# A change to a kernel

A Trainium2 kernel in Tile. Each change is traced through the code before it is run; then its result is given, and at the end why.

## The kernel

This version passes the check below.

~~~python
from contextlib import ExitStack
import concourse.bass as bass
import concourse.tile as tile
from concourse import mybir
from concourse.masks import make_identity
from concourse._compat import with_exitstack
F32 = mybir.dt.float32
AF = mybir.ActivationFunctionType
ALU = mybir.AluOpType
AX = mybir.AxisListType
PSUM = bass.MemoryType.PSUM
P = 128
EPS = 1e-5
@with_exitstack
def kernel_body(
    ctx: ExitStack,
    tc: tile.TileContext,
    x: bass.AP,
    ctx_in: bass.AP,
    g_xattn: bass.AP,
    g_ffn: bass.AP,
    ln_gamma: bass.AP,
    ln_beta: bass.AP,
    w_q: bass.AP,
    w_kv: bass.AP,
    w_out: bass.AP,
    b_out: bass.AP,
    gate: bass.AP,
    gate_w: bass.AP,
    gate_b: bass.AP,
    expert_w: bass.AP,
    expert_b: bass.AP,
    out: bass.AP,
):
    nc = tc.nc
    B, S, D = x.shape
    SK = ctx_in.shape[1]
    INNER = w_q.shape[1]
    DH = 64
    H = INNER // DH
    NPAIR = H // 2
    NC = D // P
    NE = expert_w.shape[0]
    NG = gate_w.shape[0]
    KM = 64
    SL = 16
    KR = SK - KM
    assert 0 < KR < SL and NPAIR * P == INNER and NPAIR == 8
    MAIN = H * KM
    REST = H * SL
    COLS = MAIN + REST
    NKC = COLS // P
    ONE = MAIN + KR
    ONE_PAIR = 0
    TPB = S // P
    NT = B * TPB
    SCALE = DH ** -0.5
    xf = x.flatten_outer_dims().rearrange("(t p) d -> t p d", p=P)
    of = out.flatten_outer_dims().rearrange("(t p) d -> t p d", p=P)
    const = ctx.enter_context(tc.tile_pool(name="const", bufs=1))
    ps_s = ctx.enter_context(tc.tile_pool(name="ps_s", bufs=1, space=PSUM))
    ps_t = ctx.enter_context(tc.tile_pool(name="ps_t", bufs=2, space=PSUM))
    ps_m = ctx.enter_context(tc.tile_pool(name="ps_m", bufs=3, space=PSUM))
    def tr_tile(name):
        return ps_t.tile([P, 4, P], F32, tag="tr", name=name)
    def mm_tile(name):
        return ps_m.tile([P, 512], F32, tag="mm", name=name)
    ident = const.tile([P, P], F32, name="ident")
    make_identity(nc, ident)
    eps_t = const.tile([P, 1], F32, name="eps_t")
    nc.gpsimd.memset(eps_t, EPS)
    revidx = const.tile([P, NG], F32, name="revidx")
    for e in range(NG):
        nc.gpsimd.memset(revidx[:, e : e + 1], float(NG - e))
    onehot = const.tile([P, 2 * SL], F32, name="onehot")
    nc.gpsimd.memset(onehot, 0.0)
    nc.gpsimd.memset(onehot[0:1, KR : KR + 1], 1.0)
    attn = const.tile([P, COLS], F32, name="attn")
    nc.gpsimd.memset(attn[:, MAIN:], 0.0)
    nc.gpsimd.memset(attn[:, ONE : ONE + 1], 1.0)
    blk = const.tile([P, NPAIR, P + 2 * SL], F32, name="blk")
    nc.gpsimd.memset(blk, 0.0)
    gam = const.tile([P, NC], F32, name="gam")
    bet = const.tile([P, NC], F32, name="bet")
    gates = const.tile([P, 3], F32, name="gates")
    gbias = const.tile([P, NG], F32, name="gbias")
    bout = const.tile([P, D], F32, name="bout")
    nc.gpsimd.memset(bout, 0.0)
    ebias = const.tile([NE, D], F32, name="ebias")
    gwT = const.tile([P, NC, NG], F32, name="gwT")
    nc.gpsimd.dma_start(gam, ln_gamma.rearrange("(c p) -> p c", p=P))
    nc.gpsimd.dma_start(bet, ln_beta.rearrange("(c p) -> p c", p=P))
    for n, g in enumerate((g_xattn, gate, g_ffn)):
        nc.gpsimd.dma_start(gates[:, n : n + 1], g.partition_broadcast(P))
    nc.gpsimd.dma_start(gbias, gate_b.partition_broadcast(P))
    nc.gpsimd.dma_start(bout[0:1, :], b_out.unsqueeze(0))
    nc.gpsimd.dma_start(ebias, expert_b)
    tg = const.tile([P, 3], F32, name="tg")
    nc.scalar.activation(tg, gates, AF.Tanh)
    gx = const.tile([P, 1], F32, name="gx")
    nc.vector.tensor_mul(gx, tg[:, 0:1], tg[:, 1:2])
    gf = tg[:, 2:3]
    kT = const.tile([P, NPAIR, B * SK], F32, name="kT")
    vT = const.tile([P, NPAIR, B * SK], F32, name="vT")
    wqT = const.tile([P, NPAIR, D], F32, name="wqT")
    wout = const.tile([P, NPAIR, D], F32, name="wout")
    we = [const.tile([P, NC, D], F32, name=f"we{e}") for e in range(NE)]
    m_sb = const.tile([P, NC, COLS], F32, name="m_sb")
    vw = const.tile([P, NKC, D], F32, name="vw")
    with tc.tile_pool(name="setup", bufs=1) as sp, tc.tile_pool(name="wstream", bufs=4) as wsp:
        cn = sp.tile([SK, B, D], F32, name="cn")
        nc.sync.dma_start(cn, ctx_in.rearrange("b k d -> k b d"))
        cT = sp.tile([P, NC, B * SK], F32, name="cT")
        for c in range(NC):
            ptr = tr_tile(f"ctr{c}")
            for b in range(B):
                nc.tensor.transpose(
                    ptr[:, b, :SK], cn[:, b, c * P : (c + 1) * P], ident[:SK, :SK]
                )
            nc.vector.tensor_copy(
                cT[:, c, :].rearrange("p (b k) -> p b k", b=B), ptr[:, :, :SK]
            )
        for s in range(INNER // P):
            w = wsp.tile([P, NC, 2 * P], F32, tag="ws", name=f"wkv{s}")
            nc.sync.dma_start(
                w, w_kv[:, s * 2 * P : (s + 1) * 2 * P].rearrange("(c p) n -> p c n", p=P)
            )
            for half in range(2):
                j = 2 * s + half
                pk = mm_tile(f"pkv{j}")
                for c in range(NC):
                    nc.tensor.matmul(
                        pk[:, : B * SK],
                        w[:, c, half * P : (half + 1) * P],
                        cT[:, c, :],
                        start=(c == 0),
                        stop=(c == NC - 1),
                    )
                dst = kT[:, j, :] if j < NPAIR else vT[:, j - NPAIR, :]
                if half:
                    nc.vector.tensor_copy(dst, pk[:, : B * SK])
                else:
                    nc.scalar.copy(dst, pk[:, : B * SK])
        for c in range(NC):
            w = wsp.tile([P, INNER], F32, tag="ws", name=f"wq{c}")
            nc.sync.dma_start(w, w_q[c * P : (c + 1) * P, :])
            for g in range(NPAIR // 4):
                ptr = tr_tile(f"qtr{c}_{g}")
                for jj in range(4):
                    j = 4 * g + jj
                    nc.tensor.transpose(ptr[:, jj, :], w[:, j * P : (j + 1) * P], ident)
                nc.vector.tensor_copy(
                    wqT[:, 4 * g : 4 * g + 4, c * P : (c + 1) * P], ptr
                )
        nc.sync.dma_start(wout, w_out.rearrange("(j p) n -> p j n", p=P))
        gwn = sp.tile([NG, D], F32, name="gwn")
        nc.gpsimd.dma_start(gwn, gate_w)
        ptr = tr_tile("gtr")
        for c in range(NC):
            nc.tensor.transpose(
                ptr[:, c, :NG], gwn[:, c * P : (c + 1) * P], ident[:NG, :NG]
            )
        nc.vector.tensor_copy(gwT, ptr[:, :, :NG])
    work = ctx.enter_context(tc.tile_pool(name="work", bufs=2))
    small = ctx.enter_context(tc.tile_pool(name="small", bufs=3))
    def fill_blk(b, src):
        k0 = b * SK
        for hh in range(2):
            r = slice(hh * DH, (hh + 1) * DH)
            nc.gpsimd.tensor_copy(
                blk[r, :, hh * KM : (hh + 1) * KM], src[r, :, k0 : k0 + KM]
            )
            nc.gpsimd.tensor_copy(
                blk[r, :, P + hh * SL : P + hh * SL + KR], src[r, :, k0 + KM : k0 + SK]
            )
    def build_m(b):
        fill_blk(b, kT)
        for c in range(NC):
            cs = slice(c * P, (c + 1) * P)
            for q in range(2):
                pm = mm_tile(f"pm{b}_{c}_{q}")
                for jj in range(4):
                    j = 4 * q + jj
                    nc.tensor.matmul(
                        pm[:, jj * P : (jj + 1) * P],
                        wqT[:, j, cs],
                        blk[:, j, :P],
                        start=True,
                        stop=True,
                    )
                nc.scalar.copy(m_sb[:, c, q * 512 : (q + 1) * 512], pm)
            pm = mm_tile(f"pm{b}_{c}_r")
            for j in range(NPAIR):
                nc.tensor.matmul(
                    pm[:, j * 2 * SL : (j + 1) * 2 * SL],
                    wqT[:, j, cs],
                    blk[:, j, P:],
                    start=True,
                    stop=True,
                )
            nc.scalar.copy(m_sb[:, c, MAIN:], pm[:, :REST])
    def build_vw(b):
        fill_blk(b, vT)
        for j in range(NPAIR):
            pv = mm_tile(f"pv{b}_{j}")
            nc.tensor.matmul(pv, blk[:, j, :P], wout[:, j, :], start=True, stop=True)
            nc.scalar.copy(vw[:, j, :], pv)
        for q in range(2):
            pv = mm_tile(f"pvr{b}_{q}")
            for jj in range(4):
                j = 4 * q + jj
                with_bias = j == ONE_PAIR
                rows = pv[jj * 2 * SL : (jj + 1) * 2 * SL, :]
                nc.tensor.matmul(
                    rows, blk[:, j, P:], wout[:, j, :], start=True, stop=not with_bias
                )
                if with_bias:
                    nc.tensor.matmul(rows, onehot, bout, start=False, stop=True)
            nc.scalar.copy(vw[:, NPAIR + q, :], pv)
    def layernorm(dst, src, name):
        st = small.tile([P, 6], F32, tag="st", name=f"st_{name}")
        nc.vector.bn_stats(st, src)
        mv = small.tile([P, 2], F32, tag="mv", name=f"mv_{name}")
        nc.vector.bn_aggr(mv, st)
        sd = small.tile([P, 1], F32, tag="sd", name=f"sd_{name}")
        nc.scalar.activation(sd, mv[:, 1:2], AF.Sqrt, bias=eps_t)
        rs = small.tile([P, 1], F32, tag="rs", name=f"rs_{name}")
        nc.vector.reciprocal(rs, sd)
        nc.vector.tensor_scalar(dst, src, mv[:, 0:1], rs, ALU.subtract, ALU.mult)
    xs, xnTs, x1s, hTs, cws = {}, {}, {}, {}, {}
    def load_x(i):
        xt = work.tile([P, D], F32, tag="x", name=f"x_{i}", bufs=3)
        nc.sync.dma_start(xt, xf[i])
        xs[i] = xt
    def prep(i):
        y = work.tile([P, D], F32, tag="y", name=f"y_{i}", bufs=1)
        layernorm(y, xs[i], f"a{i}")
        layernorm(y, y, f"b{i}")
        ptr = tr_tile(f"xtr{i}")
        for c in range(NC):
            nc.tensor.transpose(ptr[:, c, :], y[:, c * P : (c + 1) * P], ident)
        xnT = work.tile([P, NC, P], F32, tag="xnT", name=f"xnT_{i}", bufs=1)
        for c in range(NC):
            nc.scalar.activation(
                xnT[:, c, :],
                ptr[:, c, :],
                AF.Identity,
                bias=bet[:, c : c + 1],
                scale=gam[:, c : c + 1],
            )
        xnTs[i] = xnT
    def heads(t, n0, n1, width):
        return t[:, n0:n1].rearrange("p (h k) -> p h k", k=width)
    def scores_softmax(i):
        xnT = xnTs.pop(i)
        sc = ps_s.tile([P, COLS], F32, tag="sc", name=f"sc_{i}")
        for n0 in range(0, COLS, 512):
            n1 = min(n0 + 512, COLS)
            for c in range(NC):
                nc.tensor.matmul(
                    sc[:, n0:n1],
                    xnT[:, c, :],
                    m_sb[:, c, n0:n1],
                    start=(c == 0),
                    stop=(c == NC - 1),
                )
        s_main, a_main = heads(sc, 0, MAIN, KM), heads(attn, 0, MAIN, KM)
        s_rest = heads(sc, MAIN, COLS, SL)[:, :, :KR]
        a_rest = heads(attn, MAIN, COLS, SL)[:, :, :KR]
        mx = small.tile([P, H], F32, tag="mx", name=f"mx_{i}")
        mr = small.tile([P, H], F32, tag="mr", name=f"mr_{i}")
        nc.vector.tensor_reduce(mx, s_main, AX.X, ALU.max)
        nc.vector.tensor_reduce(mr, s_rest, AX.X, ALU.max)
        nc.vector.tensor_tensor(mx, mx, mr, ALU.max)
        for a, s, w in ((a_main, s_main, KM), (a_rest, s_rest, KR)):
            nc.vector.tensor_tensor(
                a, s, mx.unsqueeze(2).to_broadcast([P, H, w]), ALU.subtract
            )
            nc.scalar.activation(a, a, AF.Exp, scale=SCALE)
        sm = small.tile([P, H], F32, tag="sm", name=f"sm_{i}")
        sr = small.tile([P, H], F32, tag="sr", name=f"sr_{i}")
        nc.vector.tensor_reduce(sm, a_main, AX.X, ALU.add)
        nc.vector.tensor_reduce(sr, a_rest, AX.X, ALU.add)
        nc.vector.tensor_tensor(sm, sm, sr, ALU.add)
        ri = small.tile([P, H], F32, tag="ri", name=f"ri_{i}")
        nc.vector.reciprocal(ri, sm)
        for a, w in ((a_main, KM), (a_rest, KR)):
            nc.vector.tensor_tensor(
                a, a, ri.unsqueeze(2).to_broadcast([P, H, w]), ALU.mult
            )
    def attend(i):
        aTs = []
        for k0 in range(0, NKC, 4):
            n = min(4, NKC - k0)
            ptr = tr_tile(f"atr{i}_{k0}")
            for k in range(n):
                nc.tensor.transpose(
                    ptr[:, k, :], attn[:, (k0 + k) * P : (k0 + k + 1) * P], ident
                )
            aT = work.tile([P, 4, P], F32, tag="aT", name=f"aT_{i}_{k0}", bufs=3)
            nc.scalar.copy(aT[:, :n, :], ptr[:, :n, :])
            aTs.append(aT)
        po = mm_tile(f"po{i}")
        for k in range(NKC):
            nc.tensor.matmul(
                po, aTs[k // 4][:, k % 4, :], vw[:, k, :], start=(k == 0), stop=(k == NKC - 1)
            )
        x1 = work.tile([P, D], F32, tag="x1", name=f"x1_{i}", bufs=3)
        nc.vector.scalar_tensor_tensor(x1, po, gx, xs.pop(i), ALU.mult, ALU.add)
        x1s[i] = x1
    def norm_h(i):
        h = work.tile([P, D], F32, tag="h", name=f"h_{i}", bufs=1)
        layernorm(h, x1s[i], f"h{i}")
        ptr = tr_tile(f"htr{i}")
        for c in range(NC):
            nc.tensor.transpose(ptr[:, c, :], h[:, c * P : (c + 1) * P], ident)
        hT = work.tile([P, NC, P], F32, tag="hT", name=f"hT_{i}")
        nc.scalar.copy(hT, ptr)
        hTs[i] = hT
    def route(i):
        hT = hTs[i]
        pg = mm_tile(f"pg{i}")
        for c in range(NC):
            nc.tensor.matmul(
                pg[:, :NG], hT[:, c, :], gwT[:, c, :], start=(c == 0), stop=(c == NC - 1)
            )
        def t10(tag):
            return small.tile([P, NG], F32, tag=tag, name=f"{tag}_{i}")
        def t1(tag):
            return small.tile([P, 1], F32, tag=tag, name=f"{tag}_{i}")
        lg, p, c1, c2, s1, p2 = (t10(t) for t in ("lg", "p", "c1", "c2", "s1", "p2"))
        nm, se, rse, m1, b1, m2, b2, dn, dz, rd = (
            t1(t) for t in ("nm", "se", "rse", "m1", "b1", "m2", "b2", "dn", "dz", "rd")
        )
        nc.vector.tensor_tensor(lg, pg[:, :NG], gbias, ALU.add)
        nc.vector.tensor_reduce(nm, lg, AX.X, ALU.max, negate=True)
        nc.scalar.activation(p, lg, AF.Exp, bias=nm)
        nc.vector.tensor_reduce(se, p, AX.X, ALU.add)
        nc.vector.reciprocal(rse, se)
        nc.vector.tensor_scalar(p, p, rse, None, ALU.mult)
        nc.vector.tensor_reduce(m1, p, AX.X, ALU.max)
        nc.vector.scalar_tensor_tensor(c1, p, m1, revidx, ALU.is_equal, ALU.mult)
        nc.vector.tensor_reduce(b1, c1, AX.X, ALU.max)
        nc.vector.tensor_scalar(s1, c1, b1, None, ALU.is_equal)
        nc.vector.scalar_tensor_tensor(p2, s1, -2.0, p, ALU.mult, ALU.add)
        nc.vector.tensor_reduce(m2, p2, AX.X, ALU.max)
        nc.vector.scalar_tensor_tensor(c2, p2, m2, revidx, ALU.is_equal, ALU.mult)
        nc.vector.tensor_reduce(b2, c2, AX.X, ALU.max)
        nc.vector.scalar_tensor_tensor(s1, c2, b2, s1, ALU.is_equal, ALU.add)
        cw = small.tile([P, NE], F32, tag="cw", name=f"cw_{i}")
        nc.vector.tensor_tensor(cw, s1[:, :NE], p[:, :NE], ALU.mult)
        nc.vector.tensor_reduce(dn, cw, AX.X, ALU.add)
        nc.vector.tensor_scalar(dz, dn, 0.0, None, ALU.is_le)
        nc.vector.tensor_tensor(dn, dn, dz, ALU.add)
        nc.vector.reciprocal(rd, dn)
        nc.vector.tensor_scalar(cw, cw, rd, gf, ALU.mult, ALU.mult)
        cws[i] = cw
    def expert_bias(i):
        ptr = tr_tile(f"wtr{i}")
        nc.tensor.transpose(ptr[:NE, 0, :], cws[i], ident)
        cwT = small.tile([NE, P], F32, tag="cwT", name=f"cwT_{i}")
        nc.scalar.copy(cwT, ptr[:NE, 0, :])
        pb = mm_tile(f"pb{i}")
        nc.tensor.matmul(pb, cwT, ebias, start=True, stop=True)
        nc.vector.tensor_tensor(x1s[i], pb, x1s[i], ALU.add)
    def experts(i, es):
        for e in es:
            pe = mm_tile(f"pe{i}_{e}")
            for c in range(NC):
                nc.tensor.matmul(
                    pe, hTs[i][:, c, :], we[e][:, c, :], start=(c == 0), stop=(c == NC - 1)
                )
            nc.vector.scalar_tensor_tensor(
                x1s[i], pe, cws[i][:, e : e + 1], x1s[i], ALU.mult, ALU.add
            )
    load_x(0)
    load_x(1)
    for e in range(NE):
        nc.scalar.dma_start(we[e], expert_w[e].rearrange("(c p) n -> p c n", p=P))
    prep(0)
    build_m(0)
    build_vw(0)
    for i in range(NT + 1):
        last = i % TPB == TPB - 1 and i < NT - 1
        if i + 2 < NT:
            load_x(i + 2)
        if i < NT:
            scores_softmax(i)
            if last:
                build_m(i // TPB + 1)
        if i > 0:
            expert_bias(i - 1)
            experts(i - 1, range(NE // 2))
        if i < NT:
            attend(i)
            if last:
                build_vw(i // TPB + 1)
        if i + 1 < NT:
            prep(i + 1)
        if i < NT:
            norm_h(i)
        if i > 0:
            experts(i - 1, range(NE // 2, NE))
            nc.sync.dma_start(of[i - 1], x1s.pop(i - 1))
            hTs.pop(i - 1), cws.pop(i - 1)
        if i < NT:
            route(i)
_INS = [
    'x', 'ctx_1024', 'g_xattn', 'g_ffn', 'L0_xattn_ln_gamma', 'L0_xattn_ln_beta',
    'L0_xattn_w_q', 'L0_xattn_w_kv', 'L0_xattn_w_out', 'L0_xattn_b_out', 'L0_xattn_gate',
    'L0_ffn_gate_w', 'L0_ffn_gate_b', 'L0_ffn_expert_w', 'L0_ffn_expert_b',
]
_OUTS = [((4, 2048, 512), 'float32')]
def kernel(**inputs):
    import numpy as _np
    import concourse.bacc as _bacc
    import concourse.tile as _tile
    from concourse import mybir as _mybir
    from concourse.bass_utils import run_bass_kernel_spmd as _run
    nc = _bacc.Bacc("TRN2", target_bir_lowering=False, num_devices=1)
    arrays, args = {}, []
    for name in _INS:
        a = _np.ascontiguousarray(inputs[name])
        arrays[f"in_{name}_dram"] = a
        args.append(nc.dram_tensor(f"in_{name}_dram", a.shape, _mybir.dt.from_np(a.dtype), kind="ExternalInput").ap())
    for i, (shape, dtype) in enumerate(_OUTS):
        dt = _mybir.dt.from_np(_np.dtype(dtype))
        args.append(nc.dram_tensor(f"out_{i}_dram", shape, dt, kind="ExternalOutput").ap())
    with _tile.TileContext(nc) as tc:
        kernel_body(tc, *args)
    r = _run(nc, [arrays], core_ids=[0])
    got = tuple(r.results[0][f"out_{i}_dram"] for i in range(len(_OUTS)))
    return got[0]
~~~

## The check

Each version is built for the chip and then run in the instruction-level simulator with its race detector on. The run must end, and the outputs must be finite and agree with the reference within bounds. A version can fail by a data race, a semaphore race, a deadlock, NaN or inf, wrong values, a read of memory that it has not written, or a refusal by the build. The simulator fills memory that was never written with NaN and refuses most reads of bytes that still belong to an earlier tile. Tile gives a tile its slot at its first write; tiles of one tag take their slots in the order in which the code first writes them, while other ready work may be reordered; a deadlock over slots is found when the kernel is built.

## Change 1, to the kernel above

~~~diff
--- before.py
+++ after.py
@@ -5,10 +5,14 @@
 from concourse.masks import make_identity
 from concourse._compat import with_exitstack
 F32 = mybir.dt.float32
+BF16 = mybir.dt.bfloat16
+I32 = mybir.dt.int32
+U32 = mybir.dt.uint32
 AF = mybir.ActivationFunctionType
 ALU = mybir.AluOpType
 AX = mybir.AxisListType
 PSUM = bass.MemoryType.PSUM
+ENG = mybir.EngineType
 P = 128
 EPS = 1e-5
 @with_exitstack
@@ -42,25 +46,30 @@
     NC = D // P
     NE = expert_w.shape[0]
     NG = gate_w.shape[0]
-    KM = 64
-    SL = 16
-    KR = SK - KM
-    assert 0 < KR < SL and NPAIR * P == INNER and NPAIR == 8
-    MAIN = H * KM
-    REST = H * SL
-    COLS = MAIN + REST
-    NKC = COLS // P
-    ONE = MAIN + KR
-    ONE_PAIR = 0
+    assert NPAIR * P == INNER and NPAIR == 8
+    W2 = 2 * SK
+    COLS = H * SK
+    NKC = -(-(COLS + 1) // P)
+    KLAST = COLS + 1 - (NKC - 1) * P
+    PADC = NKC * P
     TPB = S // P
     NT = B * TPB
+    T = NT * P
     SCALE = DH ** -0.5
+    ROW = 528
+    CAP = T
+    NROWS = NE * CAP
+    BIG = 4 * NROWS
+    NS = NT + NE
+    GAP = W2 + P
     xf = x.flatten_outer_dims().rearrange("(t p) d -> t p d", p=P)
-    of = out.flatten_outer_dims().rearrange("(t p) d -> t p d", p=P)
+    of = out.flatten_outer_dims()
+    oft = of.rearrange("(t p) d -> t p d", p=P)
     const = ctx.enter_context(tc.tile_pool(name="const", bufs=1))
     ps_s = ctx.enter_context(tc.tile_pool(name="ps_s", bufs=1, space=PSUM))
     ps_t = ctx.enter_context(tc.tile_pool(name="ps_t", bufs=2, space=PSUM))
     ps_m = ctx.enter_context(tc.tile_pool(name="ps_m", bufs=3, space=PSUM))
+    hb = [tc.dram_tile([NROWS, ROW], F32, name=f"hb{k}") for k in range(2)]
     def tr_tile(name):
         return ps_t.tile([P, 4, P], F32, tag="tr", name=name)
     def mm_tile(name):
@@ -69,24 +78,47 @@
     make_identity(nc, ident)
     eps_t = const.tile([P, 1], F32, name="eps_t")
     nc.gpsimd.memset(eps_t, EPS)
-    revidx = const.tile([P, NG], F32, name="revidx")
-    for e in range(NG):
-        nc.gpsimd.memset(revidx[:, e : e + 1], float(NG - e))
-    onehot = const.tile([P, 2 * SL], F32, name="onehot")
+    ones_b = const.tile([P, P], BF16, name="ones_b")
+    nc.gpsimd.memset(ones_b, 1.0)
+    upper = const.tile([P, P], BF16, name="upper")
+    nc.gpsimd.memset(upper, 1.0)
+    nc.gpsimd.affine_select(
+        upper, upper, pattern=[[1, P]], compare_op=ALU.is_gt, fill=0.0,
+        base=0, channel_multiplier=-1,
+    )
+    iota_e = const.tile([P, NG], F32, name="iota_e")
+    nc.gpsimd.iota(iota_e, [[1, NG]], base=0, channel_multiplier=0, allow_small_or_imprecise_dtypes=True)
+    rowoff = const.tile([P, 2, NG], F32, name="rowoff")
+    nc.gpsimd.memset(rowoff, float(BIG))
+    for k in range(2):
+        for e in range(NE):
+            nc.gpsimd.memset(rowoff[:, k, e : e + 1], float(e * CAP))
+    tokid = const.tile([P, NT], I32, name="tokid")
+    nc.gpsimd.iota(tokid, [[P, NT]], base=0, channel_multiplier=1)
+    onehot = const.tile([P, P], F32, name="onehot")
     nc.gpsimd.memset(onehot, 0.0)
-    nc.gpsimd.memset(onehot[0:1, KR : KR + 1], 1.0)
-    attn = const.tile([P, COLS], F32, name="attn")
-    nc.gpsimd.memset(attn[:, MAIN:], 0.0)
-    nc.gpsimd.memset(attn[:, ONE : ONE + 1], 1.0)
-    blk = const.tile([P, NPAIR, P + 2 * SL], F32, name="blk")
-    nc.gpsimd.memset(blk, 0.0)
+    nc.gpsimd.memset(onehot[0:1, KLAST - 1 : KLAST], 1.0)
+    attns = []
+    for n in range(2):
+        a = const.tile([P, COLS + 1], F32, name=f"attn{n}")
+        nc.gpsimd.memset(a[:, COLS:], 1.0)
+        attns.append(a)
+    rows = []
+    for n in range(4):
+        r = const.tile([P, ROW], F32, name=f"row{n}")
+        nc.gpsimd.memset(r[:, D:], 0.0)
+        rows.append(r)
+    blks = []
+    for n in range(2):
+        b = const.tile([P, NPAIR * GAP + P], F32, name=f"blk{n}")
+        nc.gpsimd.memset(b, 0.0)
+        blks.append(b)
     gam = const.tile([P, NC], F32, name="gam")
     bet = const.tile([P, NC], F32, name="bet")
     gates = const.tile([P, 3], F32, name="gates")
     gbias = const.tile([P, NG], F32, name="gbias")
     bout = const.tile([P, D], F32, name="bout")
     nc.gpsimd.memset(bout, 0.0)
-    ebias = const.tile([NE, D], F32, name="ebias")
     gwT = const.tile([P, NC, NG], F32, name="gwT")
     nc.gpsimd.dma_start(gam, ln_gamma.rearrange("(c p) -> p c", p=P))
     nc.gpsimd.dma_start(bet, ln_beta.rearrange("(c p) -> p c", p=P))
@@ -94,17 +126,23 @@
         nc.gpsimd.dma_start(gates[:, n : n + 1], g.partition_broadcast(P))
     nc.gpsimd.dma_start(gbias, gate_b.partition_broadcast(P))
     nc.gpsimd.dma_start(bout[0:1, :], b_out.unsqueeze(0))
-    nc.gpsimd.dma_start(ebias, expert_b)
     tg = const.tile([P, 3], F32, name="tg")
     nc.scalar.activation(tg, gates, AF.Tanh)
     gx = const.tile([P, 1], F32, name="gx")
     nc.vector.tensor_mul(gx, tg[:, 0:1], tg[:, 1:2])
     gf = tg[:, 2:3]
-    kT = const.tile([P, NPAIR, B * SK], F32, name="kT")
-    vT = const.tile([P, NPAIR, B * SK], F32, name="vT")
-    wqT = const.tile([P, NPAIR, D], F32, name="wqT")
-    wout = const.tile([P, NPAIR, D], F32, name="wout")
-    we = [const.tile([P, NC, D], F32, name=f"we{e}") for e in range(NE)]
+    big = const.tile([P, NE * NC * D], F32, name="big")
+    we = big.rearrange("p (e c d) -> p e c d", e=NE, c=NC)
+    o = 0
+    wqT = big[:, o : o + NPAIR * D].rearrange("p (j d) -> p j d", j=NPAIR)
+    o += NPAIR * D
+    wout = big[:, o : o + NPAIR * D].rearrange("p (j d) -> p j d", j=NPAIR)
+    o += NPAIR * D
+    kT = big[:, o : o + NPAIR * B * SK].rearrange("p (j k) -> p j k", j=NPAIR)
+    o += NPAIR * B * SK
+    vT = big[:, o : o + NPAIR * B * SK].rearrange("p (j k) -> p j k", j=NPAIR)
+    o += NPAIR * B * SK
+    assert o <= NE * NC * D
     m_sb = const.tile([P, NC, COLS], F32, name="m_sb")
     vw = const.tile([P, NKC, D], F32, name="vw")
     with tc.tile_pool(name="setup", bufs=1) as sp, tc.tile_pool(name="wstream", bufs=4) as wsp:
@@ -163,60 +201,47 @@
         nc.vector.tensor_copy(gwT, ptr[:, :, :NG])
     work = ctx.enter_context(tc.tile_pool(name="work", bufs=2))
     small = ctx.enter_context(tc.tile_pool(name="small", bufs=3))
-    def fill_blk(b, src):
-        k0 = b * SK
+    def fill_blk(blk, b, src):
+        v = blk[:, : NPAIR * GAP].rearrange("p (j g) -> p j g", j=NPAIR)
         for hh in range(2):
             r = slice(hh * DH, (hh + 1) * DH)
             nc.gpsimd.tensor_copy(
-                blk[r, :, hh * KM : (hh + 1) * KM], src[r, :, k0 : k0 + KM]
-            )
-            nc.gpsimd.tensor_copy(
-                blk[r, :, P + hh * SL : P + hh * SL + KR], src[r, :, k0 + KM : k0 + SK]
+                v[r, :, P + hh * SK : P + (hh + 1) * SK], src[r, :, b * SK : (b + 1) * SK]
             )
     def build_m(b):
-        fill_blk(b, kT)
-        for c in range(NC):
-            cs = slice(c * P, (c + 1) * P)
-            for q in range(2):
-                pm = mm_tile(f"pm{b}_{c}_{q}")
-                for jj in range(4):
-                    j = 4 * q + jj
+        blk = blks[0]
+        fill_blk(blk, b, kT)
+        for j0, j1 in ((0, 3), (3, 6), (6, 8)):
+            for c in range(NC):
+                pm = mm_tile(f"pm{b}_{c}_{j0}")
+                for j in range(j0, j1):
                     nc.tensor.matmul(
-                        pm[:, jj * P : (jj + 1) * P],
-                        wqT[:, j, cs],
-                        blk[:, j, :P],
+                        pm[:, (j - j0) * W2 : (j - j0 + 1) * W2],
+                        wqT[:, j, c * P : (c + 1) * P],
+                        blk[:, j * GAP + P : (j + 1) * GAP],
                         start=True,
                         stop=True,
                     )
-                nc.scalar.copy(m_sb[:, c, q * 512 : (q + 1) * 512], pm)
-            pm = mm_tile(f"pm{b}_{c}_r")
-            for j in range(NPAIR):
+                nc.scalar.copy(m_sb[:, c, j0 * W2 : j1 * W2], pm[:, : (j1 - j0) * W2])
+    def build_vw(b):
+        blk = blks[1]
+        fill_blk(blk, b, vT)
+        for k in range(NKC):
+            js = [j for j in range(NPAIR) if j * W2 < (k + 1) * P and (j + 1) * W2 > k * P]
+            last = k == NKC - 1
+            pv = mm_tile(f"pv{b}_{k}")
+            for n, j in enumerate(js):
+                a = j * GAP + P + k * P - j * W2
                 nc.tensor.matmul(
-                    pm[:, j * 2 * SL : (j + 1) * 2 * SL],
-                    wqT[:, j, cs],
-                    blk[:, j, P:],
-                    start=True,
-                    stop=True,
+                    pv,
+                    blk[:, a : a + P],
+                    wout[:, j, :],
+                    start=(n == 0),
+                    stop=(n == len(js) - 1 and not last),
                 )
-            nc.scalar.copy(m_sb[:, c, MAIN:], pm[:, :REST])
-    def build_vw(b):
-        fill_blk(b, vT)
-        for j in range(NPAIR):
-            pv = mm_tile(f"pv{b}_{j}")
-            nc.tensor.matmul(pv, blk[:, j, :P], wout[:, j, :], start=True, stop=True)
-            nc.scalar.copy(vw[:, j, :], pv)
-        for q in range(2):
-            pv = mm_tile(f"pvr{b}_{q}")
-            for jj in range(4):
-                j = 4 * q + jj
-                with_bias = j == ONE_PAIR
-                rows = pv[jj * 2 * SL : (jj + 1) * 2 * SL, :]
-                nc.tensor.matmul(
-                    rows, blk[:, j, P:], wout[:, j, :], start=True, stop=not with_bias
-                )
-                if with_bias:
-                    nc.tensor.matmul(rows, onehot, bout, start=False, stop=True)
-            nc.scalar.copy(vw[:, NPAIR + q, :], pv)
+            if last:
+                nc.tensor.matmul(pv, onehot, bout, start=False, stop=True)
+            nc.scalar.copy(vw[:, k, :], pv)
     def layernorm(dst, src, name):
         st = small.tile([P, 6], F32, tag="st", name=f"st_{name}")
         nc.vector.bn_stats(st, src)
@@ -227,19 +252,19 @@
         rs = small.tile([P, 1], F32, tag="rs", name=f"rs_{name}")
         nc.vector.reciprocal(rs, sd)
         nc.vector.tensor_scalar(dst, src, mv[:, 0:1], rs, ALU.subtract, ALU.mult)
-    xs, xnTs, x1s, hTs, cws = {}, {}, {}, {}, {}
+    xs, xnTs, x1s, hrs, masks = {}, {}, {}, {}, {}
     def load_x(i):
-        xt = work.tile([P, D], F32, tag="x", name=f"x_{i}", bufs=3)
+        xt = work.tile([P, D], F32, tag="x", name=f"x_{i}", bufs=4)
         nc.sync.dma_start(xt, xf[i])
         xs[i] = xt
     def prep(i):
-        y = work.tile([P, D], F32, tag="y", name=f"y_{i}", bufs=1)
+        y = work.tile([P, D], F32, tag="y", name=f"y_{i}", bufs=2)
         layernorm(y, xs[i], f"a{i}")
         layernorm(y, y, f"b{i}")
         ptr = tr_tile(f"xtr{i}")
         for c in range(NC):
             nc.tensor.transpose(ptr[:, c, :], y[:, c * P : (c + 1) * P], ident)
-        xnT = work.tile([P, NC, P], F32, tag="xnT", name=f"xnT_{i}", bufs=1)
+        xnT = work.tile([P, NC, P], F32, tag="xnT", name=f"xnT_{i}", bufs=2)
         for c in range(NC):
             nc.scalar.activation(
                 xnT[:, c, :],
@@ -249,8 +274,8 @@
                 scale=gam[:, c : c + 1],
             )
         xnTs[i] = xnT
-    def heads(t, n0, n1, width):
-        return t[:, n0:n1].rearrange("p (h k) -> p h k", k=width)
+    def heads(t):
+        return t[:, :COLS].rearrange("p (h k) -> p h k", k=SK)
     def scores_softmax(i):
         xnT = xnTs.pop(i)
         sc = ps_s.tile([P, COLS], F32, tag="sc", name=f"sc_{i}")
@@ -264,147 +289,315 @@
                     start=(c == 0),
                     stop=(c == NC - 1),
                 )
-        s_main, a_main = heads(sc, 0, MAIN, KM), heads(attn, 0, MAIN, KM)
-        s_rest = heads(sc, MAIN, COLS, SL)[:, :, :KR]
-        a_rest = heads(attn, MAIN, COLS, SL)[:, :, :KR]
+        attn = attns[i % 2]
+        s, a = heads(sc), heads(attn)
         mx = small.tile([P, H], F32, tag="mx", name=f"mx_{i}")
-        mr = small.tile([P, H], F32, tag="mr", name=f"mr_{i}")
-        nc.vector.tensor_reduce(mx, s_main, AX.X, ALU.max)
-        nc.vector.tensor_reduce(mr, s_rest, AX.X, ALU.max)
-        nc.vector.tensor_tensor(mx, mx, mr, ALU.max)
-        for a, s, w in ((a_main, s_main, KM), (a_rest, s_rest, KR)):
-            nc.vector.tensor_tensor(
-                a, s, mx.unsqueeze(2).to_broadcast([P, H, w]), ALU.subtract
-            )
-            nc.scalar.activation(a, a, AF.Exp, scale=SCALE)
+        nc.vector.tensor_reduce(mx, s, AX.X, ALU.max)
+        nc.vector.tensor_tensor(
+            a, s, mx.unsqueeze(2).to_broadcast([P, H, SK]), ALU.subtract
+        )
+        nc.scalar.activation(attn[:, :COLS], attn[:, :COLS], AF.Exp, scale=SCALE)
         sm = small.tile([P, H], F32, tag="sm", name=f"sm_{i}")
-        sr = small.tile([P, H], F32, tag="sr", name=f"sr_{i}")
-        nc.vector.tensor_reduce(sm, a_main, AX.X, ALU.add)
-        nc.vector.tensor_reduce(sr, a_rest, AX.X, ALU.add)
-        nc.vector.tensor_tensor(sm, sm, sr, ALU.add)
+        nc.vector.tensor_reduce(sm, a, AX.X, ALU.add)
         ri = small.tile([P, H], F32, tag="ri", name=f"ri_{i}")
         nc.vector.reciprocal(ri, sm)
-        for a, w in ((a_main, KM), (a_rest, KR)):
-            nc.vector.tensor_tensor(
-                a, a, ri.unsqueeze(2).to_broadcast([P, H, w]), ALU.mult
-            )
+        nc.vector.tensor_tensor(
+            a, a, ri.unsqueeze(2).to_broadcast([P, H, SK]), ALU.mult
+        )
     def attend(i):
+        attn = attns[i % 2]
         aTs = []
         for k0 in range(0, NKC, 4):
             n = min(4, NKC - k0)
             ptr = tr_tile(f"atr{i}_{k0}")
-            for k in range(n):
-                nc.tensor.transpose(
-                    ptr[:, k, :], attn[:, (k0 + k) * P : (k0 + k + 1) * P], ident
-                )
             aT = work.tile([P, 4, P], F32, tag="aT", name=f"aT_{i}_{k0}", bufs=3)
-            nc.scalar.copy(aT[:, :n, :], ptr[:, :n, :])
+            for k in range(k0, k0 + n):
+                m = KLAST if k == NKC - 1 else P
+                nc.tensor.transpose(ptr[:m, k - k0, :], attn[:, k * P : k * P + m], ident)
+            full = n if k0 + n < NKC else n - 1
+            nc.scalar.copy(aT[:, :full, :], ptr[:, :full, :])
+            if full < n:
+                nc.scalar.copy(aT[:KLAST, full, :], ptr[:KLAST, full, :])
             aTs.append(aT)
         po = mm_tile(f"po{i}")
         for k in range(NKC):
+            m = KLAST if k == NKC - 1 else P
             nc.tensor.matmul(
-                po, aTs[k // 4][:, k % 4, :], vw[:, k, :], start=(k == 0), stop=(k == NKC - 1)
+                po, aTs[k // 4][:m, k % 4, :], vw[:m, k, :], start=(k == 0), stop=(k == NKC - 1)
             )
         x1 = work.tile([P, D], F32, tag="x1", name=f"x1_{i}", bufs=3)
         nc.vector.scalar_tensor_tensor(x1, po, gx, xs.pop(i), ALU.mult, ALU.add)
-        x1s[i] = x1
-    def norm_h(i):
-        h = work.tile([P, D], F32, tag="h", name=f"h_{i}", bufs=1)
-        layernorm(h, x1s[i], f"h{i}")
+        st = nc.scalar.dma_start(oft[i], x1)
+        hr = rows[i % 4]
+        layernorm(hr[:, :D], x1, f"h{i}")
+        hrs[i] = hr
+    def gate_logits(i):
+        hr = hrs[i]
         ptr = tr_tile(f"htr{i}")
         for c in range(NC):
-            nc.tensor.transpose(ptr[:, c, :], h[:, c * P : (c + 1) * P], ident)
-        hT = work.tile([P, NC, P], F32, tag="hT", name=f"hT_{i}")
+            nc.tensor.transpose(ptr[:, c, :], hr[:, c * P : (c + 1) * P], ident)
+        hT = work.tile([P, NC, P], F32, tag="hT", name=f"hT_{i}", bufs=3)
         nc.scalar.copy(hT, ptr)
-        hTs[i] = hT
-    def route(i):
-        hT = hTs[i]
         pg = mm_tile(f"pg{i}")
         for c in range(NC):
             nc.tensor.matmul(
                 pg[:, :NG], hT[:, c, :], gwT[:, c, :], start=(c == 0), stop=(c == NC - 1)
             )
-        def t10(tag):
-            return small.tile([P, NG], F32, tag=tag, name=f"{tag}_{i}")
-        def t1(tag):
-            return small.tile([P, 1], F32, tag=tag, name=f"{tag}_{i}")
-        lg, p, c1, c2, s1, p2 = (t10(t) for t in ("lg", "p", "c1", "c2", "s1", "p2"))
-        nm, se, rse, m1, b1, m2, b2, dn, dz, rd = (
-            t1(t) for t in ("nm", "se", "rse", "m1", "b1", "m2", "b2", "dn", "dz", "rd")
-        )
+        return pg
+    csum = [small.tile([P, 2, NG], BF16, tag="cs", name="cs_init")]
+    nc.vector.memset(csum[0], 0.0)
+    scatters = []
+    def choose(i, pg):
+        def t1(tag, n=1, dt=F32):
+            return small.tile([P, n], dt, tag=tag, name=f"{tag}_{i}")
+        lg, p, v8, w2, wk = t1("lg", NG), t1("p", NG), t1("v8", 8), t1("w2", 2), t1("wk", 2)
+        i8 = t1("i8", 8, U32)
+        nm, se, rse, dn, rd = (t1(t) for t in ("nm", "se", "rse", "dn", "rd"))
         nc.vector.tensor_tensor(lg, pg[:, :NG], gbias, ALU.add)
         nc.vector.tensor_reduce(nm, lg, AX.X, ALU.max, negate=True)
         nc.scalar.activation(p, lg, AF.Exp, bias=nm)
         nc.vector.tensor_reduce(se, p, AX.X, ALU.add)
         nc.vector.reciprocal(rse, se)
         nc.vector.tensor_scalar(p, p, rse, None, ALU.mult)
-        nc.vector.tensor_reduce(m1, p, AX.X, ALU.max)
-        nc.vector.scalar_tensor_tensor(c1, p, m1, revidx, ALU.is_equal, ALU.mult)
-        nc.vector.tensor_reduce(b1, c1, AX.X, ALU.max)
-        nc.vector.tensor_scalar(s1, c1, b1, None, ALU.is_equal)
-        nc.vector.scalar_tensor_tensor(p2, s1, -2.0, p, ALU.mult, ALU.add)
-        nc.vector.tensor_reduce(m2, p2, AX.X, ALU.max)
-        nc.vector.scalar_tensor_tensor(c2, p2, m2, revidx, ALU.is_equal, ALU.mult)
-        nc.vector.tensor_reduce(b2, c2, AX.X, ALU.max)
-        nc.vector.scalar_tensor_tensor(s1, c2, b2, s1, ALU.is_equal, ALU.add)
-        cw = small.tile([P, NE], F32, tag="cw", name=f"cw_{i}")
-        nc.vector.tensor_tensor(cw, s1[:, :NE], p[:, :NE], ALU.mult)
-        nc.vector.tensor_reduce(dn, cw, AX.X, ALU.add)
-        nc.vector.tensor_scalar(dz, dn, 0.0, None, ALU.is_le)
-        nc.vector.tensor_tensor(dn, dn, dz, ALU.add)
+        nc.vector.max(v8, p)
+        nc.vector.max_index(i8, v8, p)
+        idx = t1("idx", 2)
+        nc.vector.tensor_copy(idx, i8[:, 0:2])
+        msk = small.tile([P, 2, NG], BF16, tag="msk", name=f"msk_{i}")
+        nc.vector.tensor_tensor(
+            msk,
+            iota_e.unsqueeze(1).to_broadcast([P, 2, NG]),
+            idx.unsqueeze(2).to_broadcast([P, 2, NG]),
+            ALU.is_equal,
+        )
+        masks[i] = msk
+        nc.vector.scalar_tensor_tensor(
+            w2, idx, float(NE), v8[:, 0:2], ALU.is_lt, ALU.mult
+        )
+        nc.vector.tensor_reduce(dn, w2, AX.X, ALU.add)
+        nc.vector.scalar_tensor_tensor(dn, dn, 0.0, dn, ALU.is_le, ALU.add)
         nc.vector.reciprocal(rd, dn)
-        nc.vector.tensor_scalar(cw, cw, rd, gf, ALU.mult, ALU.mult)
-        cws[i] = cw
-    def expert_bias(i):
-        ptr = tr_tile(f"wtr{i}")
-        nc.tensor.transpose(ptr[:NE, 0, :], cws[i], ident)
-        cwT = small.tile([NE, P], F32, tag="cwT", name=f"cwT_{i}")
-        nc.scalar.copy(cwT, ptr[:NE, 0, :])
-        pb = mm_tile(f"pb{i}")
-        nc.tensor.matmul(pb, cwT, ebias, start=True, stop=True)
-        nc.vector.tensor_tensor(x1s[i], pb, x1s[i], ALU.add)
-    def experts(i, es):
-        for e in es:
-            pe = mm_tile(f"pe{i}_{e}")
-            for c in range(NC):
-                nc.tensor.matmul(
-                    pe, hTs[i][:, c, :], we[e][:, c, :], start=(c == 0), stop=(c == NC - 1)
-                )
-            nc.vector.scalar_tensor_tensor(
-                x1s[i], pe, cws[i][:, e : e + 1], x1s[i], ALU.mult, ALU.add
-            )
-    load_x(0)
-    load_x(1)
-    for e in range(NE):
-        nc.scalar.dma_start(we[e], expert_w[e].rearrange("(c p) n -> p c n", p=P))
+        hr = hrs[i]
+        nc.vector.tensor_scalar(hr[:, D : D + 2], w2, rd, gf, ALU.mult, ALU.mult)
+        nc.gpsimd.tensor_copy(hr[:, D + 2 : D + 3].bitcast(I32), tokid[:, i : i + 1])
+    def dispatch(i):
+        msk, hr = masks.pop(i), hrs.pop(i)
+        c0 = csum[0]
+        pp = mm_tile(f"pp{i}")
+        m2 = msk.rearrange("p k e -> p (k e)")
+        nc.tensor.matmul(pp[:, : 2 * NG], upper, m2, start=True, stop=False)
+        nc.tensor.matmul(
+            pp[:, : 2 * NG], ones_b, c0.rearrange("p k e -> p (k e)"), start=False, stop=True
+        )
+        c1 = small.tile([P, 2, NG], BF16, tag="cs", name=f"cs_{i}")
+        nc.vector.tensor_tensor(c1, c0, msk, ALU.add)
+        csum[0] = c1
+        pos = small.tile([P, 2, NG], F32, tag="pos", name=f"pos_{i}")
+        nc.vector.tensor_tensor(
+            pos, pp[:, : 2 * NG].rearrange("p (k e) -> p k e", k=2), rowoff, ALU.add
+        )
+        nc.vector.tensor_tensor(pos, pos, msk, ALU.mult)
+        dst = small.tile([P, 2], I32, tag="dst", name=f"dst_{i}")
+        with nc.allow_low_precision("row numbers are whole and below 2^24"):
+            nc.vector.tensor_reduce(dst, pos, AX.X, ALU.add)
+        for k in range(2):
+            ins = nc.gpsimd.indirect_dma_start(
+                out=hb[k],
+                out_offset=bass.IndirectOffsetOnAxis(ap=dst[:, k : k + 1], axis=0),
+                in_=hr[:, :],
+                in_offset=None,
+                bounds_check=NROWS - 1,
+                oob_is_err=False,
+            )
+            tc.declare_no_dep(ins.ins, group="scatter", reason="rows of one bucket differ")
+            tc.add_to_no_dep_group("scatter", ins.ins)
+    for i in range(3):
+        load_x(i)
     prep(0)
     build_m(0)
     build_vw(0)
+    scores_softmax(0)
+    prep(1)
     for i in range(NT + 1):
-        last = i % TPB == TPB - 1 and i < NT - 1
+        if i + 3 < NT:
+            load_x(i + 3)
+        if i + 1 < NT:
+            if (i + 1) % TPB == 0:
+                build_m((i + 1) // TPB)
+            scores_softmax(i + 1)
+        pg = gate_logits(i - 1) if i > 0 else None
         if i + 2 < NT:
-            load_x(i + 2)
-        if i < NT:
-            scores_softmax(i)
-            if last:
-                build_m(i // TPB + 1)
+            prep(i + 2)
         if i > 0:
-            expert_bias(i - 1)
-            experts(i - 1, range(NE // 2))
+            choose(i - 1, pg)
         if i < NT:
             attend(i)
-            if last:
-                build_vw(i // TPB + 1)
-        if i + 1 < NT:
-            prep(i + 1)
-        if i < NT:
-            norm_h(i)
+            if (i + 1) % TPB == 0 and i + 1 < NT:
+                build_vw((i + 1) // TPB)
         if i > 0:
-            experts(i - 1, range(NE // 2, NE))
-            nc.sync.dma_start(of[i - 1], x1s.pop(i - 1))
-            hTs.pop(i - 1), cws.pop(i - 1)
-        if i < NT:
-            route(i)
+            dispatch(i - 1)
+        if i == NT - TPB + 1:
+            for e in range(NE):
+                nc.sync.dma_start(we[:, e], expert_w[e].rearrange("(c p) n -> p c n", p=P))
+    pc = mm_tile("pc")
+    nc.tensor.matmul(
+        pc[:, : 2 * NG], ones_b, csum[0].rearrange("p k e -> p (k e)"), start=True, stop=True
+    )
+    ph = ctx.enter_context(tc.tile_pool(name="ph2", bufs=1))
+    eb = m_sb.rearrange("p c n -> p (c n)")[:, : NE * D].rearrange("p (e d) -> p e d", e=NE)
+    nc.sync.dma_start(eb, expert_b.partition_broadcast(P))
+    cnt = ph.tile([P, 2, NE], F32, name="cnt")
+    nc.vector.tensor_copy(
+        cnt, pc[:, : 2 * NG].rearrange("p (k e) -> p k e", k=2)[:, :, :NE]
+    )
+    it = ph.tile([P, NS], F32, name="it")
+    nc.gpsimd.iota(it, [[1, NS]], base=0, channel_multiplier=0, allow_small_or_imprecise_dtypes=True)
+    i128 = ph.tile([P, NT], F32, name="i128")
+    nc.gpsimd.iota(i128, [[P, NT]], base=0, channel_multiplier=0, allow_small_or_imprecise_dtypes=True)
+    iota_p = ph.tile([P, 1], F32, name="iota_p")
+    nc.gpsimd.iota(iota_p, [[0, 1]], base=0, channel_multiplier=1, allow_small_or_imprecise_dtypes=True)
+    cmp = ph.tile([P, NE, NT], F32, name="cmp")
+    nt = ph.tile([P, 2, NE], F32, name="nt")
+    send = ph.tile([P, 2, NE], F32, name="send")
+    for k in range(2):
+        nc.vector.tensor_tensor(
+            cmp,
+            cnt[:, k, :].unsqueeze(2).to_broadcast([P, NE, NT]),
+            i128.unsqueeze(1).to_broadcast([P, NE, NT]),
+            ALU.is_gt,
+        )
+        nc.vector.tensor_reduce(nt[:, k, :], cmp, AX.X, ALU.add)
+    nc.vector.tensor_copy(send, nt)
+    for e in range(1, NE):
+        nc.vector.tensor_tensor(
+            send[:, :, e : e + 1], send[:, :, e : e + 1], send[:, :, e - 1 : e], ALU.add
+        )
+    end = ph.tile([P, 2, NE + 1], F32, name="end")
+    nc.vector.memset(end[:, :, NE:], 0.0)
+    nc.vector.tensor_tensor(end[:, :, :NE], send, nt, ALU.subtract)
+    nc.vector.scalar_tensor_tensor(
+        end[:, :, :NE], end[:, :, :NE], float(P), cnt, ALU.mult, ALU.add
+    )
+    dend = ph.tile([P, 2, NE], F32, name="dend")
+    nc.vector.tensor_tensor(dend, end[:, :, 1:], end[:, :, :NE], ALU.subtract)
+    drow = ph.tile([P, 2, NE], F32, name="drow")
+    nc.vector.tensor_scalar(drow, nt, -float(P), float(CAP), ALU.mult, ALU.add)
+    r0 = ph.tile([P, 2, NS], I32, name="r0")
+    ei = ph.tile([P, 2, NS], I32, name="ei")
+    ok = ph.tile([P, 2, NS], I32, name="ok")
+    ge = ph.tile([P, NS, NE], F32, name="ge")
+    gm = ph.tile([P, NS, NE], F32, name="gm")
+    f1 = ph.tile([P, NS], F32, name="f1")
+    f2 = ph.tile([P, NS], F32, name="f2")
+    f3 = ph.tile([P, NS], F32, name="f3")
+    def per_tile(v):
+        return v.unsqueeze(1).to_broadcast([P, NS, NE])
+    for k in range(2):
+        nc.vector.tensor_tensor(
+            ge, it.unsqueeze(2).to_broadcast([P, NS, NE]), per_tile(send[:, k, :]), ALU.is_ge
+        )
+        nc.vector.tensor_reduce(f1, ge, AX.X, ALU.add)
+        nc.vector.tensor_scalar(ei[:, k, :], f1, float(NE - 1), None, ALU.min)
+        nc.vector.tensor_tensor(gm, ge, per_tile(drow[:, k, :]), ALU.mult)
+        nc.vector.tensor_reduce(f2, gm, AX.X, ALU.add)
+        nc.vector.scalar_tensor_tensor(f2, it, float(P), f2, ALU.mult, ALU.add)
+        nc.vector.tensor_scalar(
+            r0[:, k, :], f2, float(NROWS - P), None, ALU.min
+        )
+        nc.vector.tensor_tensor(gm, ge, per_tile(dend[:, k, :]), ALU.mult)
+        nc.vector.tensor_reduce(f3, gm, AX.X, ALU.add)
+        nc.vector.scalar_tensor_tensor(f3, it, -float(P), f3, ALU.mult, ALU.add)
+        nc.vector.tensor_scalar(f3, f3, end[:, k, 0:1], None, ALU.add)
+        nc.vector.tensor_scalar(ok[:, k, :], f3, iota_p, None, ALU.is_gt)
+    slots = [(k, s) for k in range(2) for s in range(NS)]
+    hss, toks, accs, hsTs, prev = {}, {}, {}, {}, {"ga": [], "sa": []}
+    def slot_load(n):
+        k, s = slots[n]
+        r = nc.values_load(
+            r0[0:1, k, s : s + 1],
+            engines=[ENG.SP],
+            min_val=0,
+            max_val=NROWS - P,
+            skip_runtime_bounds_check_because="the table clamps it",
+        )
+        hs = rows[n % 4]
+        nc.sync.dma_start(hs, hb[k][bass.ds(r, P), :])
+        hss[n] = hs
+    def slot_acc(n):
+        k, s = slots[n]
+        hs = hss[n]
+        tok = small.tile([P, 1], I32, tag="tok", name=f"tok_{n}", bufs=6)
+        nc.vector.memset(tok, BIG)
+        nc.vector.copy_predicated(tok, ok[:, k, s : s + 1], hs[:, D + 2 : D + 3].bitcast(I32))
+        toks[n] = tok
+        acc = work.tile([P, D], F32, tag="x", name=f"acc_{n}", bufs=4)
+        ins = nc.gpsimd.indirect_dma_start(
+            out=acc,
+            out_offset=None,
+            in_=of,
+            in_offset=bass.IndirectOffsetOnAxis(ap=tok[:, 0:1], axis=0),
+            bounds_check=T - 1,
+            oob_is_err=False,
+        )
+        tc.declare_no_dep(ins.ins, group=f"sc{k}", reason="tokens of one pass differ")
+        tc.add_to_no_dep_group(f"ga{k}", ins.ins)
+        accs[n] = acc
+    def slot_tr(n):
+        hs = hss[n]
+        ptr = tr_tile(f"str{n}")
+        for c in range(NC):
+            nc.tensor.transpose(ptr[:, c, :], hs[:, c * P : (c + 1) * P], ident)
+        hsT = work.tile([P, NC, P], F32, tag="hT", name=f"hsT_{n}", bufs=3)
+        nc.scalar.copy(hsT, ptr)
+        hsTs[n] = hsT
+    def slot_mm(n):
+        k, s = slots[n]
+        e = nc.values_load(
+            ei[0:1, k, s : s + 1],
+            engines=[ENG.PE, ENG.DVE],
+            min_val=0,
+            max_val=NE - 1,
+            skip_runtime_bounds_check_because="the table clamps it",
+        )
+        hsT = hsTs.pop(n)
+        pe = mm_tile(f"pe{n}")
+        for c in range(NC):
+            nc.tensor.matmul(
+                pe,
+                hsT[:, c, :],
+                we[:, bass.ds(e, 1), c, :].rearrange("p e d -> p (e d)"),
+                start=(c == 0),
+                stop=(c == NC - 1),
+            )
+        hs, acc, tok = hss.pop(n), accs.pop(n), toks.pop(n)
+        t = work.tile([P, D], F32, tag="y", name=f"yb_{n}", bufs=2)
+        nc.vector.tensor_tensor(
+            t, pe, eb[:, bass.ds(e, 1), :].rearrange("p e d -> p (e d)"), ALU.add
+        )
+        nc.vector.scalar_tensor_tensor(
+            acc, t, hs[:, D + k : D + k + 1], acc, ALU.mult, ALU.add
+        )
+        ins = nc.gpsimd.indirect_dma_start(
+            out=of,
+            out_offset=bass.IndirectOffsetOnAxis(ap=tok[:, 0:1], axis=0),
+            in_=acc,
+            in_offset=None,
+            bounds_check=T - 1,
+            oob_is_err=False,
+        )
+        tc.declare_no_dep(ins.ins, group=f"sc{k}", reason="tokens of one pass differ")
+        tc.declare_no_dep(ins.ins, group=f"ga{k}", reason="tokens of one pass differ")
+        tc.add_to_no_dep_group(f"sc{k}", ins.ins)
+    N = len(slots)
+    for n in range(-3, N):
+        if 0 <= n + 3 < N:
+            slot_load(n + 3)
+        if 0 <= n + 2 < N:
+            slot_acc(n + 2)
+        if 0 <= n + 1 < N:
+            slot_tr(n + 1)
+        if n >= 0:
+            slot_mm(n)
 _INS = [
     'x', 'ctx_1024', 'g_xattn', 'g_ffn', 'L0_xattn_ln_gamma', 'L0_xattn_ln_beta',
     'L0_xattn_w_q', 'L0_xattn_w_kv', 'L0_xattn_w_out', 'L0_xattn_b_out', 'L0_xattn_gate',
~~~

### Trace

1. The diff, in its order.
- Constants: `BF16`, `I32`, `U32`, `ENG`; `W2`, `COLS = H * SK`, `NKC`, `KLAST`, `CAP = T`, `NROWS`, `BIG`, `NS`, `GAP`.
- DRAM tiles `hb[0]`, `hb[1]`, each [NROWS, 528] fp32.
- New constants: `ones_b`, `upper`, `iota_e`, `rowoff`, `tokid`, `onehot`; two `attns`, four `rows`, two `blks`.
- `big` holds `wqT`, `wout`, `kT`, `vT` first and the expert weights `we` later.
- `build_m`, `build_vw`, softmax and `attend` use packed columns.
- Tags: x 4 buffers, y 2, xnT 2, hT 3.
- `choose` and `dispatch` replace `route`; rows are scattered to `hb`.
- Phase two: tables `r0`, `ei`, `ok`, then 2·NS slots of load, gather, transpose, matmul and scatter.

2. Sizes. The output gives B = 4, S = 2048, D = 512, so NT = 64, T = 8192, NC = 4. INNER is 1024, H = 16. The removed assertion gives 65 ≤ SK ≤ 79. NE and NG are not printed; NE = 8 and NG = 10 serve as sample values. PSUM: `sc` is at most 1264 fp32, three banks; `ps_t` two, `ps_m` three; eight in all, which fits.

3. Does `build_vw` read outside its block? With SK = 77, W2 = 154, GAP = 282. For k = 1: j = 0 gives a = 256, data columns 128..153 and then 102 zero columns of the next gap; j = 1 gives a = 282 + 128 + 128 - 154 = 384, 26 zeros and then data. The last P columns close the far end. KLAST = 1233 - 1152 = 81, and `onehot` puts the bias at row 80, which meets attention column 1232, set by `memset(a[:, COLS:], 1.0)`. The packing is right. Three pairs are 462 columns in `build_m`, under 512. The one value of SK that would leave `js` empty at the last k is 72; the printed lines do not fix SK.

4. Is `big` overwritten early? It needs 2·8·512 + 2·8·4·77 = 13120 elements against 8·4·512 = 16384. `we` is loaded at i = 49; the last `build_m` and `build_vw` run at i = 47. Reads precede writes in program order, over one tile. `eb` in `m_sb` needs 4096 of 4928 elements and follows the last scores. Closed.

5. Space, for the samples: `big` 65536, attns 9864, rows 8448, blks 19072, `m_sb` 19712, `vw` 20480, about 6 KiB of small constants, work 17·2048 = 34816, and about 10 KiB for `ph2`. This is near 195 KiB, below the roughly 208 KiB usable that the Trainium skill's SBUF page gives. The sum is over 5 KiB short of the limit.

6. Slot order. At iteration i, x tiles i..i+3 are live in four slots, and x_{i-1} was last read in `attend(i - 1)`. `xnT`, `y` and `aT` (NKC = 10, three tiles) fit likewise. In phase two, hs n..n+3 use four `rows`, acc n..n+2 use four x slots, and tok three of six. No cycle of waits appears.

7. Routing numbers. `upper[p, j]` is 1 for j > p, so the first matmul counts earlier tokens in the tile, and `ones_b` with `c0` counts earlier tiles. `c0` stays at or below 64, exact in bf16. Choices at or above NE get `BIG` and fall out at `bounds_check=NROWS - 1`. Each token has one row per pass, so rows of one scatter are distinct, as the skill's DMA page requires of scatter indices. Token ids pass as raw int32 bits. The rows' columns beyond D + 2 are zeroed. Sound.

8. Ordering of accumulation on `of`. Pass 0 gathers and scatters share distinct tokens. The pass 1 gather is exempted only from its own `sc1`, so it still follows the `sc0` scatters traced before it. Whether the no-dependency calls keep all earlier writers is not printed; no verdict rests on it.

9. Who writes the bytes that `slot_load` reads? The only writer of `hb` is the scatter in `dispatch`, one row per token with a real expert. No line clears `hb`. The load is `nc.sync.dma_start(hs, hb[k][bass.ds(r, P), :])`, always 128 whole rows. If expert 0 has 1000 tokens, its eighth tile begins at row 896 and rows 1000..1023 were never written. The simulator fills these with NaN.

10. Can that be avoided by the counts? The total of ceil(count/128) is at most floor((8192 + 8·127)/128) = 71 tiles, while NS = 72, so slot 71 of each pass is always empty. There `ge` is all ones, f2 = 71·128 + 65536 - 128·total ≥ 65536, and `ALU.min` gives 65408. Rows 65408..65535 are written only if expert 7 takes over 8064 of 8192 tokens. Unwritten rows are therefore read on practically any data and every schedule.

11. Is the NaN masked before arithmetic? `copy_predicated` protects only `tok`. `slot_tr` transposes all of `hs` with no mask: `nc.tensor.transpose(ptr[:, c, :], hs[:, c * P : (c + 1) * P], ident)`, then copies it through ScalarE. `hsT` holds NaN columns, `pe` holds NaN rows, and `t` and `acc` follow. If the transpose moves data exactly, NaN stays in rows whose `tok` is `BIG`, and the final scatter drops them, so the output could be finite. NaN nonetheless arises on the way, in TensorE, ScalarE and VectorE results.

12. The gather skips rows too. For `tok = BIG` the row is out of bounds and `acc` is not written, yet `scalar_tensor_tensor(acc, t, ..., acc, ...)` reads all 128 partitions. Those bytes come from an earlier x tile. This occurs in `slot_mm(n)`, after `slot_tr(n)`, so it is met later than the NaN.

13. Remaining operands. `r0`, `ei` and `ok` are SBUF tables, fully written over both k. No GpSimd instruction touches PSUM. `values_load` names SP for the load and PE plus DVE for the expert index, which are the users. Nothing else stands out.

14. Weighing. Steps 9 to 11 are certain on every schedule: padding rows of `hb` are NaN and are transposed and multiplied unmasked. Step 12 follows as a read of an earlier x tile's bytes in `acc`. A pass would need the simulator to accept NaN in discarded rows. The forecast is NaN on the way, first at the transposes of a partly filled or empty slot.

Verdict before the run: it produces NaN or inf (chance of passing: 33 in 100).

### Result

The version produced NaN or inf.

~~~text
NonfiniteError: hb0_69 has 4752 nan elements, 7.03125%
~~~

## Trying a fix

Step 9 found this: 4752 elements are 9 rows of `ROW` = 528, and 7.03125% is 9 of 128. `slot_load` reads whole tiles of `hb[0]`, padding included. Step 10 names its sibling, the empty-slot rows, mended here too; `acc` of step 12 is filled as well.

~~~diff
--- before.py
+++ after.py
@@ -457,4 +457,24 @@
     iota_p = ph.tile([P, 1], F32, name="iota_p")
     nc.gpsimd.iota(iota_p, [[0, 1]], base=0, channel_multiplier=1, allow_small_or_imprecise_dtypes=True)
+    zrow = ph.tile([P, ROW], F32, name="zrow")
+    nc.gpsimd.memset(zrow, 0.0)
+    padf = ph.tile([P, 2, NE], F32, name="padf")
+    pado = ph.tile([P, 2, NE], F32, name="pado")
+    padi = ph.tile([P, 2, NE], I32, name="padi")
+    nc.vector.tensor_scalar(padf, cnt, iota_p, None, ALU.add)
+    nc.vector.tensor_scalar(pado, padf, float(CAP), float(BIG), ALU.is_ge, ALU.mult)
+    nc.vector.tensor_tensor(padf, padf, pado, ALU.add)
+    nc.vector.tensor_tensor(padf, padf, rowoff[:, :, :NE], ALU.add)
+    nc.vector.tensor_copy(padi, padf)
+    for k in range(2):
+        for e in range(NE):
+            nc.gpsimd.indirect_dma_start(
+                out=hb[k],
+                out_offset=bass.IndirectOffsetOnAxis(ap=padi[:, k, e : e + 1], axis=0),
+                in_=zrow[:, :],
+                in_offset=None,
+                bounds_check=NROWS - 1,
+                oob_is_err=False,
+            )
     cmp = ph.tile([P, NE, NT], F32, name="cmp")
     nt = ph.tile([P, 2, NE], F32, name="nt")
@@ -502,4 +522,5 @@
         nc.vector.tensor_reduce(f2, gm, AX.X, ALU.add)
         nc.vector.scalar_tensor_tensor(f2, it, float(P), f2, ALU.mult, ALU.add)
+        nc.vector.scalar_tensor_tensor(f2, f2, float(NROWS), f2, ALU.is_lt, ALU.mult)
         nc.vector.tensor_scalar(
             r0[:, k, :], f2, float(NROWS - P), None, ALU.min
@@ -532,4 +553,5 @@
         toks[n] = tok
         acc = work.tile([P, D], F32, tag="x", name=f"acc_{n}", bufs=4)
+        nc.vector.memset(acc, 0.0)
         ins = nc.gpsimd.indirect_dma_start(
             out=acc,
~~~

Zeroing 128 rows from each count covers the last tile's padding; indices past the bucket are dropped. Empty slots now start at row 0, whose tile is always whole. The memset fills `acc` where the gather skips a row. New space is about 2.3 KiB. The remaining risk is a race that the NaN hid, in the exempted gathers and scatters on `of` or those on `hb`, or an unproven dynamic operand. Chance of passing: 66 in 100.

The patched version passed the check.

The pass confirms that with the padding rows written and the empty slots pointed at written rows, nothing else fails this check; it was not run on a chip. The patch cures the fault: every row of `hb` that `slot_load` reads is written before the load, while rows outside those windows may stay unwritten. It adds 2·NE zero scatters, which take their rows from the counts and, standing outside the `scatter` group, come after the earlier scatters. Neither the row 0 redirect nor the `acc` memset was tested alone. The printed code shows no further place to mend.

## Why change 1 failed

The deciding rule is that memory never written holds NaN, which comes from the stated check, and that the check looks at a DMA's source as it is read. Before the change no such bytes existed: every expert ran over all 128 tokens of `hTs[i]`, kept in SBUF and fully written, and no bucket of variable length was stored or loaded.

On a chip the unpatched window would hold stale DRAM. `copy_predicated` leaves padding rows at `BIG`, so their results are dropped. Harm turns on whether stale NaN bits cross columns in the fp32 transpose, which neither the code nor the runs settle: unclear (not run).

The trace in hindsight. Step 9 decided it: one writer, no clearing, 128 whole rows loaded. Step 10 holds too, but the 9 rows in the message are the padding of a partly filled tile; an empty slot's window with no row written would show 128. The arithmetic of both steps holds: 9208/128 gives 71 tiles, 65408 is the clamped start, and rows 1000..1023 are unwritten in the example.

Step 14 is false in "first at the transposes of a partly filled or empty slot": the message names `hb0`, so the check stopped at the load feeding `hs`, before any transpose of that window. Step 11's spread was therefore not reached.

Step 12's rows of `acc` that the gather skips were not reached either. The patched version fills them first.

Step 5's addends come to about 190 KiB (194312 bytes), not 195 KiB, which leaves its conclusion as it is. Steps 2 and 5 rested on sample NE and NG, and step 8 left the no-dependency calls open; the passing run shows no fault there in the simulator.

To carry over. When a change packs rows into DRAM buckets and loads them back in fixed 128-row windows, count which rows of the last and of the empty windows have a writer; masking the token afterwards does not cover the load itself.
